# Placement of the tanh-scale step among the VectorE epilogue stages of the pipelined attention main loop

A Trainium2 kernel in raw Bass, reviewed for correctness before it was run.

## The reference

~~~python
import numpy as np
import jax
import jax.numpy as jnp
def _softmax(x, axis=-1):
    return jax.nn.softmax(x, axis=axis)
def _gelu(x):
    return jax.nn.gelu(x, approximate=True)
def _silu(x):
    return jax.nn.silu(x)
def _sigmoid(x):
    return jax.nn.sigmoid(x)
def _layernorm(x, axis=-1, eps=1e-5):
    m = jnp.mean(x, axis=axis, keepdims=True)
    v = jnp.var(x, axis=axis, keepdims=True)
    return (x - m) / jnp.sqrt(v + eps)
def _scatter_add(tgt, idx, src, axis=0):
    return tgt.at[idx].add(src)
def _segment_sum(src, seg, n):
    return jax.ops.segment_sum(src, seg, n)
kernel_name = 'mk_adj_preln_d1_adj_256_972561'
def setup_inputs(seed: int = 0):
    np.random.seed(seed)
    _w = jnp.asarray
    def _rec_inputs():
        import jax
        import jax.numpy as jnp
        _gk = jax.random.key(seed)
        x = -0.0005207 + 1.001 * jax.random.normal(jax.random.fold_in(_gk, 1), (8192, 256), jnp.float32)
        _a = jax.random.bernoulli(jax.random.fold_in(_gk, 2), 0.000976562, (8192, 8192))
        adj = _a.astype(jnp.int32)
        return x, adj
    x, adj = _rec_inputs()
    def _L0_gnn_setup():
        import jax, jax.numpy as jnp
        import numpy as np
        MIN_NORM = 1e-15
        EPS = 1e-07
        MASK_FILL = -9000000000000000.0
        def logmap0(x, c):
            K = 1.0 / c
            sqrtK = K ** 0.5
            y = x[:, 1:]
            y_norm = jnp.clip(jnp.linalg.norm(y, axis=-1, keepdims=True), MIN_NORM)
            theta = jnp.clip(x[:, :1] / sqrtK, 1.0 + EPS)
            res = sqrtK * jnp.arccosh(theta) * y / y_norm
            return jnp.concatenate([jnp.zeros_like(x[:, :1]), res], axis=1)
        def proj(x, c):
            K = 1.0 / c
            y = x[:, 1:]
            x0 = jnp.sqrt(K + jnp.sum(y * y, axis=-1, keepdims=True))
            return jnp.concatenate([x0, y], axis=1)
        def expmap0(u, c):
            K = 1.0 / c
            sqrtK = K ** 0.5
            x = u[:, 1:]
            x_norm = jnp.clip(jnp.linalg.norm(x, axis=-1, keepdims=True), MIN_NORM)
            theta = x_norm / sqrtK
            res = jnp.concatenate([sqrtK * jnp.cosh(theta), sqrtK * jnp.sinh(theta) * x / x_norm], axis=1)
            return proj(res, c)
        key = jax.random.key(seed)
        k1, k2, k3, k4, k5 = jax.random.split(key, 5)
        N, D_in, D_out = (8192, 256, 256)
        x = jax.random.normal(k1, (N, D_in), dtype=jnp.float32)
        adj = jax.random.randint(k2, (N, N), 0, 2, dtype=jnp.int32)
        W_gcn = jax.random.normal(k3, (D_in - 1, D_out - 1), dtype=jnp.float32)
        std_w = 1.414 * (2.0 / (D_out + D_out)) ** 0.5
        W_att = jax.random.normal(k4, (D_out, D_out), dtype=jnp.float32) * std_w
        std_a = 1.414 * (2.0 / (2 * D_out + 1)) ** 0.5
        a_att = jax.random.normal(k5, (2 * D_out, 1), dtype=jnp.float32) * std_a
        return {'x': x, 'adj': adj, 'k': 1, 'W_gcn': W_gcn, 'W_att': W_att, 'a_att': a_att}
    _L0_gnn_all = _L0_gnn_setup()
    _L0_gnn_in = {k: v for k, v in _L0_gnn_all.items() if k in ('W_gcn', 'W_att', 'a_att', )}
    del _L0_gnn_all
    return {
        "x": x,
        "adj": adj,
        "L0_gnn_W_gcn": _L0_gnn_in["W_gcn"],
        "L0_gnn_W_att": _L0_gnn_in["W_att"],
        "L0_gnn_a_att": _L0_gnn_in["a_att"],
    }
def reference(x, adj, L0_gnn_W_gcn, L0_gnn_W_att, L0_gnn_a_att):
    import jax
    import jax.numpy as jnp
    def _L0_gnn_ref(x, adj, k, W_gcn, W_att, a_att):
        import jax, jax.numpy as jnp
        import numpy as np
        MIN_NORM = 1e-15
        EPS = 1e-07
        MASK_FILL = -9000000000000000.0
        def logmap0(x, c):
            K = 1.0 / c
            sqrtK = K ** 0.5
            y = x[:, 1:]
            y_norm = jnp.clip(jnp.linalg.norm(y, axis=-1, keepdims=True), MIN_NORM)
            theta = jnp.clip(x[:, :1] / sqrtK, 1.0 + EPS)
            res = sqrtK * jnp.arccosh(theta) * y / y_norm
            return jnp.concatenate([jnp.zeros_like(x[:, :1]), res], axis=1)
        def proj(x, c):
            K = 1.0 / c
            y = x[:, 1:]
            x0 = jnp.sqrt(K + jnp.sum(y * y, axis=-1, keepdims=True))
            return jnp.concatenate([x0, y], axis=1)
        def expmap0(u, c):
            K = 1.0 / c
            sqrtK = K ** 0.5
            x = u[:, 1:]
            x_norm = jnp.clip(jnp.linalg.norm(x, axis=-1, keepdims=True), MIN_NORM)
            theta = x_norm / sqrtK
            res = jnp.concatenate([sqrtK * jnp.cosh(theta), sqrtK * jnp.sinh(theta) * x / x_norm], axis=1)
            return proj(res, c)
        c = float(k)
        N = x.shape[0]
        logx = logmap0(x, c)
        Wx = logx[:, 1:] @ W_gcn
        tmp = jnp.concatenate([jnp.zeros((N, 1), x.dtype), Wx], axis=1)
        fun7 = proj(expmap0(tmp, c), c)
        h_in = logmap0(fun7, c)
        h = h_in @ W_att
        F_ = h.shape[1]
        e = h @ a_att[:F_] + (h @ a_att[F_:]).T
        att = jnp.where(adj > 0, e, MASK_FILL)
        att = jax.nn.softmax(att, axis=1)
        h_prime = att @ h
        emb = jax.nn.elu(h_prime)
        emb = proj(emb, c)
        out = expmap0(jax.nn.sigmoid(logmap0(emb, c)), c)
        return out
    h = jnp.maximum(_layernorm(x, axis=-1), 0.0)
    x = x + _L0_gnn_ref(h, adj, 1, L0_gnn_W_gcn, L0_gnn_W_att, L0_gnn_a_att)
    return x
_drawn_inputs = setup_inputs
def setup_inputs(seed=0):
    import zlib
    import numpy as np
    out = dict(_drawn_inputs(seed))
    spreads = {}
    factors = {}
    for name, (base, spread) in spreads.items():
        noise = np.random.default_rng([zlib.crc32(name.encode()), seed]).standard_normal(out[name].shape)
        drawn = base * np.exp(spread * noise) if base else spread * noise
        out[name] = jnp.asarray(drawn.astype(out[name].dtype))
    for name, factor in factors.items():
        out[name] = (out[name] * factor).astype(out[name].dtype)
    return out
~~~

## The kernel before

This version passed the check below.

~~~python
import math
from contextlib import ExitStack
import concourse.bass as bass
from concourse import mybir
ALU = mybir.AluOpType
ACT = mybir.ActivationFunctionType
AX = mybir.AxisListType
F32 = mybir.dt.float32
BF16 = mybir.dt.bfloat16
F16 = mybir.dt.float16
U32 = mybir.dt.uint32
I32 = mybir.dt.int32
P = 128
QUAD = 4
B32 = P // QUAD
LN_EPS = 1e-5
NORM_FLOOR2 = 1e-30
THETA_MIN = 1.0 + 2.0 ** -23
ACOSH_MIN = math.acosh(THETA_MIN)
EXP_MASK = 0x7F800000
BETA = 2.0 ** -14
SQRT_MAGIC = float(0x1FBD1DF5)
def after(eng, sem, value):
    if not (isinstance(value, int) and value <= 0):
        eng.wait_ge(sem, value)
class Chain:
    def __init__(self, eng, sem, base):
        self.eng, self.sem, self.base, self.n = eng, sem, base, 0
    def __call__(self, ins):
        ins.then_inc(self.sem, 1)
        self.n += 1
        self.settle()
    def go(self, ins):
        ins.then_inc(self.sem, 1)
        self.n += 1
    def settle(self):
        self.eng.wait_ge(self.sem, self.base + self.n)
def gnn_kernel(nc, x, adj, w_gcn, w_att, a_att, out):
    N, D = x.shape
    DH = D // P
    NQ = N // QUAD
    TILES = N // P
    PAIRS = TILES // 2
    CHUNKS = 8
    CT = TILES // CHUNKS
    CP = CT // 2
    IB = 512
    BLOCKS = N // IB
    G32 = IB // B32
    QTR = 4
    QN = NQ // QTR
    UNITS = 2 * QTR
    UT = TILES // UNITS
    UM = UT // 2
    SLOTS = 2 * UT
    RT = IB // P
    with ExitStack() as ctx:
        def sb(name, shape, dt):
            return ctx.enter_context(nc.sbuf_tensor(name, shape, dt))
        def pb(name, shape, dt=F32):
            return ctx.enter_context(nc.psum_tensor(name, shape, dt))
        def sem(name):
            return ctx.enter_context(nc.semaphore(name))
        xz = sb("xz", [P, TILES * D], F32)
        xz_t = xz[:, :].rearrange("p (t d) -> p t d", d=D)
        LOADF = G32 * QN // 2
        NRAW = 2
        raw = [sb(f"raw{i}", [P, G32 * QN], BF16)[:, :] for i in range(NRAW)]
        raw += [xz[:, i * LOADF:(i + 1) * LOADF].bitcast(BF16) for i in range(QTR - NRAW)]
        rest = (QTR - NRAW) * LOADF
        def row_buffer(i):
            return xz[:, rest + i * RT * D:rest + (i + 1) * RT * D]
        uT = row_buffer(0).rearrange("p (h i) -> p h i", h=DH)
        hrow, *erow = [row_buffer(i).rearrange("p (k d) -> p k d", d=D) for i in (1, 2, 3)]
        xt = [row_buffer(i).rearrange("p (k d) -> p k d", d=D) for i in (4, 5)]
        gbuf = sb("gbuf", [P, TILES * 2 * D], F16)
        g = gbuf[:, :].rearrange("p (t s d) -> p t s d", s=2, d=D)
        ring = gbuf[:, 0:4 * 4 * D * 2].bitcast(F32)
        hb = [ring[:, i * 2 * D:(i + 1) * 2 * D].rearrange("p (e d) -> p e d", e=2) for i in range(2)]
        hT = [ring[:, (2 + i) * 2 * D:(3 + i) * 2 * D].rearrange("p (h e j) -> p h e j", h=DH, e=2) for i in range(2)]
        prep = gbuf[:, 4 * 4 * D * 2:4 * 4 * D * 2 + 4 * D].bitcast(F32)
        a2b, ub = prep[:, 0:D], prep[:, D:2 * D]
        mT = [sb(f"mT{i}", [P, UM, G32, B32], U32) for i in range(2)]
        ms = sb("ms", [P, SLOTS, IB], BF16)
        wg = sb("wg", [P, DH, D], F32)
        wa = sb("wa", [P, DH, D + 1], F32)
        cf = sb("cf", [P, TILES, 3], BF16)
        ident = sb("ident", [P, P], F32)
        ones = sb("ones", [P, P], F32)
        diag = sb("diag", [P, DH, P], F32)
        hmean = sb("hmean", [P, D], F32)
        junk_v = sb("junk_v", [P, 2, D], F32)
        junk_a = sb("junk_a", [P, D], F32)
        st = sb("st", [P, CT, 6], F32)
        c16 = sb("c16", [P, 8, CT], F32)
        s64 = sb("s64", [P, 16, TILES], F32)
        (rstd, nbias, q0, ny2, n2, c_, n_, a_, r_, w_, beta, gs, gr, tv, tmp64, tmp65) = [s64[:, i, :] for i in range(16)]
        sc = sb("sc", [P, 16], F32)
        e8 = sb("e8", [P, 16, 8], F32)
        acc = [[pb(f"acc{b}{h}", [P, IB]) for h in range(DH)] for b in range(2)]
        hp = [pb(f"hp{i}", [P, 512]) for i in range(2)]
        pm = pb("pm", [P, 512])
        pm2 = pb("pm2", [P, 512])
        hTp = [acc[0][i] for i in range(2)]
        zp = [acc[1][i] for i in range(2)]
        consts_set = sem("consts_set")
        ident_cleared = sem("ident_cleared")
        weights_loaded = sem("weights_loaded")
        x_loaded = [sem(f"x_loaded{c}") for c in range(CHUNKS)]
        prep_ready = sem("prep_ready")
        prep_multiplied = sem("prep_multiplied")
        var_ready = sem("var_ready")
        sd_ready = sem("sd_ready")
        stats_ready = sem("stats_ready")
        q_ready = sem("q_ready")
        h_ready = sem("h_ready")
        h_transposed = sem("h_transposed")
        hT_copied = sem("hT_copied")
        z_multiplied = sem("z_multiplied")
        z_copied = sem("z_copied")
        z_squared = sem("z_squared")
        v_step = sem("v_step")
        r_ready = sem("r_ready")
        v_chunk = sem("v_chunk")
        v_norm = sem("v_norm")
        v_root = sem("v_root")
        v_scale = sem("v_scale")
        v_sig = sem("v_sig")
        v_fin = sem("v_fin")
        a_step = sem("a_step")
        node_v = sem("node_v")
        node_a = sem("node_a")
        node_p = sem("node_p")
        w_ready = sem("w_ready")
        node_sum = sem("node_sum")
        split_high = sem("split_high")
        split = sem("split")
        g0_ready = sem("g0_ready")
        adj_loaded = [sem(f"adj_loaded{i}") for i in range(QTR)]
        is_set = sem("is_set")
        transposed = sem("transposed")
        scaled = sem("scaled")
        multiplied = sem("multiplied")
        acc_copied = sem("acc_copied")
        projected = sem("projected")
        hp_read = sem("hp_read")
        neg_ready = sem("neg_ready")
        exp_ready = sem("exp_ready")
        elu_ready = sem("elu_ready")
        elu_squared = sem("elu_squared")
        ln_arg = sem("ln_arg")
        ln_ready = sem("ln_ready")
        scale_ready = sem("scale_ready")
        tanh_ready = sem("tanh_ready")
        norm_ready = sem("norm_ready")
        cosh_ready = sem("cosh_ready")
        rows_ready = sem("rows_ready")
        xt_loaded = [sem(f"xt_loaded{i}") for i in range(2)]
        stored = [sem(f"stored{i}") for i in range(2)]
        x_nodes = x.rearrange("(a m w e) d -> a w m (e d)", a=QUAD, w=B32, e=2)
        x_rows = x.rearrange("(b k p) d -> b p k d", k=RT, p=P)
        out_rows = out.rearrange("(b k p) d -> b p k d", k=RT, p=P)
        adj_v = adj.rearrange("(b g i) (a n) -> b a i g n", g=G32, i=B32, a=QUAD)
        VCH = 10
        N_NORM, N_ROOT, N_SCALE, N_SIG, N_FIN = 16, 12, 2, 2 * 4 + 11, 4
        block = ctx.enter_context(nc.Block())
        @block.sync
        def _(sp):
            def load_x(c):
                for a in range(QUAD):
                    dst = xz_t[a * B32:(a + 1) * B32, bass.ts(c, CT), :]
                    sp.dma_start(dst.rearrange("p (m e) d -> p m (e d)", e=2),
                                 x_nodes[a, :, bass.ts(c, CP), :]).then_inc(x_loaded[c], 16)
            load_x(0)
            sp.wait_ge(consts_set, 4)
            sp.dma_start(wg[1:P, 0, 0:D - 1], w_gcn[0:P - 1, :]).then_inc(weights_loaded, 16)
            sp.dma_start(wg[:, 1, 0:D - 1], w_gcn[P - 1:D - 1, :]).then_inc(weights_loaded, 16)
            sp.dma_start(wa[:, 0, 0:D], w_att[1:P + 1, :]).then_inc(weights_loaded, 16)
            sp.dma_start(wa[0:P - 1, 1, 0:D], w_att[P + 1:D, :]).then_inc(weights_loaded, 16)
            sp.dma_start(a2b[:, :], a_att[D:2 * D, :].rearrange("d o -> o d").to_broadcast([P, D])).then_inc(weights_loaded, 16)
            for c in range(1, CHUNKS):
                load_x(c)
            sp.wait_ge(split, TILES)
            def load_rows(j, b):
                sp.dma_start(xt[b][:, :, :], x_rows[j, :, :, :]).then_inc(xt_loaded[b], 16)
            def store_rows(j, b):
                sp.wait_ge(rows_ready, j + 1)
                sp.dma_start(out_rows[j, :, :, :], xt[b][:, :, :]).then_inc(stored[b], 16)
            load_rows(0, 0)
            load_rows(1, 1)
            with sp.Fori(0, BLOCKS // 2 - 1) as k:
                for b in range(2):
                    store_rows(2 * k + b, b)
                    sp.wait_ge(stored[b], 16 * (k + 1))
                    load_rows(2 * k + 2 + b, b)
            for b in range(2):
                store_rows(BLOCKS - 2 + b, b)
            for b in range(2):
                sp.wait_ge(stored[b], 16 * (BLOCKS // 2))
        @block.gpsimd
        def _(pool):
            pool.memset(ident[:, :], 0.0).then_inc(ident_cleared, 1)
            pool.wait_ge(ident_cleared, 1)
            pool.affine_select(out=ident[:, :], in_=ident[:, :], compare_op=ALU.not_equal, fill=1.0, base=0,
                               pattern=[[-1, P]], channel_multiplier=1).then_inc(consts_set, 1)
            pool.memset(ones[:, :], 1.0).then_inc(consts_set, 1)
            def load_adj(ib, q):
                for a in range(QUAD):
                    dst = raw[q][a * B32:(a + 1) * B32, :].rearrange("p (g n) -> p g n", g=G32)
                    pool.dma_start(dst, adj_v[ib, a, :, :, q * QN:(q + 1) * QN]).then_inc(adj_loaded[q], 16)
            pool.wait_ge(x_loaded[CHUNKS // 2], 16 * QUAD)
            for q in range(NRAW):
                load_adj(0, q)
            for q in range(NRAW):
                pool.wait_ge(adj_loaded[q], 16 * QUAD)
                pool.tensor_scalar(raw[q], raw[q], 0.0, None, ALU.is_gt).then_inc(is_set, 1)
            for q in range(NRAW, QTR):
                pool.wait_ge(split, (q - NRAW + 1) * (TILES // QTR))
                load_adj(0, q)
            with pool.Fori(1, BLOCKS) as ib:
                for q in range(QTR):
                    pool.wait_ge(transposed, ib * UNITS + (2 * (q + 1) - UNITS))
                    load_adj(ib, q)
        @block.scalar
        def _(act):
            def deviation(c):
                act.wait_ge(var_ready, c + 1)
                act.activation(c16[:, 5, :], c16[:, 4, :], ACT.Sqrt).then_inc(sd_ready, 1)
            def h_tiles(n, k):
                after(act, h_transposed, n - 1)
                after(act, a_step, 2 * (n - 1))
                for e in range(2):
                    t = 2 * n + e
                    act.activation(hb[k % 2][:, e, :], xz_t[:, t, :], ACT.Relu,
                                   bias=nbias[:, t:t + 1], scale=rstd[:, t:t + 1]).then_inc(h_ready, 1)
            def h_square(n, k):
                act.wait_ge(h_ready, 2 * n + 2)
                for t in (2 * n, 2 * n + 1):
                    after(act, a_step, t)
                    act.activation(junk_a[:, 0:D - 1], hb[k % 2][:, t % 2, 1:D], ACT.Square,
                                   accum_out=ny2[:, t:t + 1]).then_inc(a_step, 1)
            def hT_copy(n, k):
                act.wait_ge(h_transposed, n + 1)
                after(act, z_multiplied, n - 1)
                act.activation(hT[k % 2], hTp[k % 2][:, :].rearrange("p (h e j) -> p h e j", h=DH, e=2),
                               ACT.Copy).then_inc(hT_copied, 1)
            def node_chunk(c, last=False):
                for k in range(CP):
                    n = c * CP + k
                    if k == CP - 1 and not last:
                        act.wait_ge(stats_ready, c + 2)
                    if not (last and k == CP - 1):
                        h_tiles(n + 1, k + 1)
                    h_square(n, k)
                    if k == 1 and not last:
                        deviation(c + 1)
                    hT_copy(n, k)
            deviation(0)
            act.wait_ge(stats_ready, 1)
            h_tiles(0, 0)
            for c in range(CHUNKS):
                node_chunk(c, last=(c == CHUNKS - 1))
            act.wait_ge(node_v, 1)
            act.activation(tmp64, tmp64, ACT.Sqrt).then_inc(node_a, 1)
            act.activation(ny2, ny2, ACT.Sqrt).then_inc(node_a, 1)
            act.activation(n_, n2, ACT.Sqrt).then_inc(node_a, 1)
            act.wait_ge(node_v, 2)
            act.activation(c_, c_, ACT.Ln).then_inc(node_a, 1)
            act.wait_ge(node_v, 5)
            act.activation(w_, tv, ACT.Exp, bias=sc[:, 4:5]).then_inc(node_a, 1)
            act.wait_ge(w_ready, 1)
            def scale_unit(ib, u):
                n = ib * UNITS + u
                act.wait_ge(transposed, n + 1)
                if not (isinstance(ib, int) and ib == 0 and u < 2):
                    act.wait_ge(multiplied, (n - 1) * UT)
                mv = mT[u % 2][:, :, :, :].bitcast(BF16)
                for j in range(UT):
                    src = mv[:, j // 2, :, :].rearrange("p g (i e) -> p (g i) e", e=2)[:, :, j % 2]
                    act.activation(ms[:, (u % 2) * UT + j, :], src, ACT.Copy,
                                   scale=beta[:, u * UT + j:u * UT + j + 1]).then_inc(scaled, 1)
            def exp_rows(j, b):
                for k in range(RT):
                    act.wait_ge(neg_ready, j * RT + (k + 1))
                    act.activation(erow[b][:, k, :], erow[b][:, k, :], ACT.Exp).then_inc(exp_ready, 1)
            def square_rows(j, b):
                for k in range(RT):
                    act.wait_ge(elu_ready, j * RT + (k + 1))
                    after(act, elu_squared, j * RT + k)
                    act.activation(junk_a[:, 0:D - 1], hrow[:, k, 1:D], ACT.Square,
                                   accum_out=e8[:, 0, k:k + 1]).then_inc(elu_squared, 1)
            def ln_rows(j, b):
                act.wait_ge(ln_arg, j + 1)
                act.activation(e8[:, 5, 0:RT], e8[:, 5, 0:RT], ACT.Ln).then_inc(ln_ready, 1)
            def tanh_rows(j, b):
                act.wait_ge(scale_ready, j + 1)
                for k in range(RT):
                    act.activation(erow[b][:, k, :], hrow[:, k, :], ACT.Tanh,
                                   scale=e8[:, 6, k:k + 1]).then_inc(tanh_ready, 1)
            def cosh_rows(j, b):
                act.wait_ge(norm_ready, j + 1)
                act.activation(e8[:, 10, 0:RT], e8[:, 8, 0:RT], ACT.Exp).then_inc(cosh_ready, 1)
            early = {5: exp_rows, 7: square_rows}
            late = {2: ln_rows, 3: tanh_rows, 5: cosh_rows}
            def main(ib, b, prev, prev2):
                for u in range(UNITS):
                    scale_unit(ib, u)
                    if prev2 and u in late:
                        late[u](ib - 2, b)
                    if prev and u in early:
                        early[u](ib - 1, 1 - b)
            main(0, 0, False, False)
            main(1, 1, True, False)
            with act.Fori(0, BLOCKS // 2 - 1) as k:
                for b in range(2):
                    main(2 * k + 2 + b, b, True, True)
            for j, fs in ((BLOCKS - 2, late), (BLOCKS - 1, early), (BLOCKS - 1, late)):
                for f in fs.values():
                    f(j, j % 2)
        @block.tensor
        def _(pe):
            pe.wait_ge(consts_set, 4)
            pe.wait_ge(prep_ready, 1)
            for h in range(DH):
                pe.matmul(pm[:, h * P:(h + 1) * P], ones[:, :], diag[:, h, :], start=True, stop=True)\
                  .then_inc(prep_multiplied, 1)
            def turn(n, k):
                pe.wait_ge(h_ready, 2 * n + 2)
                after(pe, hT_copied, n - 1)
                for h in range(DH):
                    for e in range(2):
                        i = pe.transpose(hTp[k % 2][:, (h * 2 + e) * P:(h * 2 + e + 1) * P],
                                         hb[k % 2][:, e, h * P:(h + 1) * P], ident[:, :])
                i.then_inc(h_transposed, 1)
            def mult(n, k):
                pe.wait_ge(hT_copied, n + 1)
                after(pe, z_copied, n - 1)
                for e in range(2):
                    for h in range(DH):
                        i = pe.matmul(zp[k % 2][:, e * D:(e + 1) * D], hT[k % 2][:, h, e, :], wg[:, h, :],
                                      start=(h == 0), stop=(h == DH - 1))
                i.then_inc(z_multiplied, 1)
            def node_chunk(c, last=False):
                for k in range(CP):
                    if not (last and k == CP - 1):
                        turn(c * CP + k + 1, k + 1)
                    mult(c * CP + k, k)
            turn(0, 0)
            pe.wait_ge(prep_ready, 2)
            for c in range(CHUNKS):
                node_chunk(c, last=(c == CHUNKS - 1))
            pe.wait_ge(node_v, 3)
            pe.transpose(pm2[0:2, 0:P], sc[:, 0:2], ident[:, :]).then_inc(node_p, 1)
            pe.wait_ge(node_v, 4)
            pe.matmul(pm2[:, P:P + 2], ones[0:2, :], sc[0:2, 6:8], start=True, stop=True).then_inc(node_p, 1)
            def multiply(ib, b, u, first):
                for j in range(UT):
                    t = u * UT + j
                    if first:
                        pe.wait_ge(split, t + 1)
                    pe.wait_ge(scaled, ib * TILES + (t + 1))
                    for h in range(DH):
                        for part in range(2):
                            i = pe.matmul(acc[b][h][:, :], g[:, t, part, h * P:(h + 1) * P], ms[:, t % SLOTS, :],
                                          start=(t == 0 and part == 0), stop=(t == TILES - 1 and part == 1))
                    i.then_inc(multiplied, 1)
                    if first:
                        for h in range(DH):
                            for part in range(2):
                                i = pe.matmul((pm, pm2)[h][:, 0:3], g[:, t, part, h * P:(h + 1) * P], cf[:, t, :],
                                              start=(t == 0 and part == 0), stop=(t == TILES - 1 and part == 1))
                        i.then_inc(node_sum, 1)
            def project(j, ks):
                pe.wait_ge(acc_copied, (j + 1) * DH)
                for k in ks:
                    if not (isinstance(j, int) and j == 0 and k < 2):
                        pe.wait_ge(hp_read, j * RT + (k - 1))
                    for h in range(DH):
                        i = pe.matmul(hp[k % 2][:, 0:D + 1], uT[:, h, k * P:(k + 1) * P], wa[:, h, :],
                                      start=(h == 0), stop=(h == DH - 1))
                    i.then_inc(projected, 1)
            def main(ib, b, prev):
                for u in range(UNITS):
                    if u == 0 and not (isinstance(ib, int) and ib < 2):
                        pe.wait_ge(acc_copied, (ib - 1) * DH)
                    multiply(ib, b, u, isinstance(ib, int) and ib == 0)
                    if prev and u == 1:
                        if isinstance(ib, int) and ib == 1:
                            pe.wait_ge(node_v, 6)
                            for h in range(DH):
                                i = pe.matmul(pm[:, D:2 * D], diag[:, h, :], wa[:, h, 0:D],
                                              start=(h == 0), stop=(h == DH - 1))
                            i.then_inc(node_p, 1)
                        project(ib - 1, (0, 1))
                    if prev and u == 4:
                        project(ib - 1, (2, 3))
            pe.wait_ge(g0_ready, 1)
            main(0, 0, False)
            main(1, 1, True)
            with pe.Fori(0, BLOCKS // 2 - 1) as k:
                for b in range(2):
                    main(2 * k + 2 + b, b, True)
            project(BLOCKS - 1, range(RT))
        @block.vector
        def _(dve):
            step = Chain(dve, v_step, 0)
            dve.memset(wg[:, :, :], 0.0).then_inc(consts_set, 1)
            step(dve.memset(wa[:, :, :], 0.0))
            dve.wait_ge(consts_set, 3)
            dve.tensor_copy(wa[:, 1, D:D + 1], ident[:, P - 1:P]).then_inc(consts_set, 1)
            def fold_weights():
                dve.wait_ge(weights_loaded, 16 * 5)
                for h in range(DH):
                    step(dve.scalar_tensor_tensor(out=junk_v[:, h, :], in0=wa[:, h, 0:D], scalar=1.0, in1=a2b[:, :],
                                                  op0=ALU.mult, op1=ALU.mult, accum_out=sc[:, 8 + h:9 + h]))
                dve.wait_ge(consts_set, 4)
                dve.tensor_scalar(diag[:, 0, :], ident[:, :], sc[:, 8:9], None, ALU.mult)
                dve.tensor_scalar(diag[:, 1, :], ident[:, :], sc[:, 9:10], None, ALU.mult).then_inc(prep_ready, 1)
                dve.wait_ge(prep_multiplied, DH)
                step(dve.tensor_copy(ub[:, :], pm[:, 0:D]))
                for h in range(DH):
                    step(dve.scalar_tensor_tensor(out=junk_v[:, h, 0:D - 1], in0=wg[:, h, 0:D - 1], scalar=1.0,
                                                  in1=ub[:, 0:D - 1], op0=ALU.mult, op1=ALU.mult,
                                                  accum_out=wg[:, h, D - 1:D]))
                dve.sem_inc(prep_ready, 1)
            s, d, cv, v, ve, sd = [c16[:, i, :] for i in range(6)]
            own = Chain(dve, v_chunk, 0)
            def statistics(c, ts):
                for t in ts:
                    i = dve.bn_stats(st[:, t, :], xz_t[:, c * CT + t, :])
                own.go(i)
            def mean_parts():
                own.settle()
                dve.tensor_tensor(s, st[:, :, 1], st[:, :, 4], ALU.add)
                dve.tensor_tensor(d, st[:, :, 1], st[:, :, 4], ALU.subtract)
                own.go(dve.tensor_tensor(cv, st[:, :, 2], st[:, :, 5], ALU.add))
            def mean_square():
                own.settle()
                own.go(dve.scalar_tensor_tensor(out=v, in0=d, scalar=0.25, in1=d, op0=ALU.mult, op1=ALU.mult))
            def variance():
                own.settle()
                own.go(dve.scalar_tensor_tensor(out=v, in0=cv, scalar=1.0 / D, in1=v, op0=ALU.mult, op1=ALU.add))
            def variance_eps():
                own.settle()
                dve.tensor_scalar(ve, v, LN_EPS, None, ALU.add).then_inc(var_ready, 1)
            def scale(c):
                dve.wait_ge(sd_ready, c + 1)
                own.go(dve.reciprocal(rstd[:, c * CT:(c + 1) * CT], sd))
            def bias(c):
                own.settle()
                cols = slice(c * CT, (c + 1) * CT)
                dve.scalar_tensor_tensor(out=nbias[:, cols], in0=s, scalar=-0.5, in1=rstd[:, cols],
                                         op0=ALU.mult, op1=ALU.mult).then_inc(stats_ready, 1)
                own.go(dve.tensor_tensor(q0[:, cols], xz_t[:, cols, 0], rstd[:, cols], ALU.mult))
            def time_shift(c):
                cols = slice(c * CT, (c + 1) * CT)
                own.settle()
                dve.wait_ge(stats_ready, c + 1)
                own.go(dve.tensor_tensor(q0[:, cols], q0[:, cols], nbias[:, cols], ALU.add))
            def time_clip(c):
                cols = slice(c * CT, (c + 1) * CT)
                own.settle()
                dve.tensor_scalar(q0[:, cols], q0[:, cols], THETA_MIN, None, ALU.max).then_inc(q_ready, 1)
            def z_copy(n, k):
                dve.wait_ge(z_multiplied, n + 1)
                dve.tensor_scalar(xz_t[:, 2 * n:2 * n + 2, :], zp[k % 2][:, :].rearrange("p (t d) -> p t d", d=D),
                                  1.0, None, ALU.mult).then_inc(z_copied, 1)
            def z_square(t):
                dve.wait_ge(z_copied, t // 2 + 1)
                after(dve, z_squared, t - 1)
                dve.scalar_tensor_tensor(out=junk_v[:, t % 2, 0:D - 1], in0=xz_t[:, t, 0:D - 1], scalar=1.0,
                                         in1=xz_t[:, t, 0:D - 1], op0=ALU.mult, op1=ALU.mult,
                                         accum_out=n2[:, t:t + 1]).then_inc(z_squared, 1)
            dve.wait_ge(x_loaded[0], 16 * QUAD)
            statistics(0, range(CT))
            mean_parts()
            mean_square()
            variance()
            variance_eps()
            scale(0)
            bias(0)
            time_shift(0)
            time_clip(0)
            fold_weights()
            dve.wait_ge(x_loaded[1], 16 * QUAD)
            statistics(1, range(CT))
            mean_parts()
            mean_square()
            variance()
            variance_eps()
            for c in range(CHUNKS):
                for k in range(CP):
                    n = c * CP + k
                    one = c < CHUNKS - 1
                    two = c < CHUNKS - 2
                    z_copy(n, k)
                    if k == 1 and one:
                        bias(c + 1)
                    if k == 0 and two:
                        dve.wait_ge(x_loaded[c + 2], 16 * QUAD)
                        statistics(c + 2, range(0, 2))
                    if k == 1 and two:
                        statistics(c + 2, range(4, 6))
                    if k == 2 and two:
                        mean_parts()
                    if k == 3 and two:
                        variance_eps()
                    z_square(2 * n)
                    if k == 1 and one:
                        time_shift(c + 1)
                    if k == 0 and two:
                        statistics(c + 2, range(2, 4))
                    if k == 1 and two:
                        statistics(c + 2, range(6, CT))
                    if k == 2 and two:
                        mean_square()
                    z_square(2 * n + 1)
                    if k == 0 and one:
                        scale(c + 1)
                    if k == 1 and one:
                        time_clip(c + 1)
                    if k == 2 and two:
                        variance()
            def turn_unit(ib, u):
                n = ib * UNITS + u
                q = u // 2
                if u % 2 == 0:
                    if not (isinstance(ib, int) and ib == 0 and q < NRAW):
                        dve.wait_ge(adj_loaded[q], (ib + 1) * (16 * QUAD))
                        dve.tensor_scalar(raw[q], raw[q], 0.0, None, ALU.is_gt).then_inc(is_set, 1)
                    dve.wait_ge(is_set, ib * QTR + (q + 1))
                if not (isinstance(ib, int) and ib == 0 and u < 2):
                    dve.wait_ge(scaled, (n - 1) * UT)
                src = raw[q].bitcast(U32).rearrange("p (g h m w) -> p h m g w", h=2, m=UM, w=B32)
                dve.transpose(mT[u % 2][:, :, :, :], src[:, u % 2]).then_inc(transposed, 1)
            dve.wait_ge(z_squared, TILES)
            dve.wait_ge(a_step, TILES)
            dve.wait_ge(q_ready, CHUNKS)
            step(dve.tensor_scalar(tmp65, q0, 1.0, None, ALU.subtract))
            step(dve.scalar_tensor_tensor(out=tmp64, in0=q0, scalar=1.0, in1=tmp65, op0=ALU.add, op1=ALU.mult))
            step(dve.tensor_scalar(ny2, ny2, NORM_FLOOR2, None, ALU.max))
            dve.tensor_scalar(n2, n2, NORM_FLOOR2, None, ALU.max).then_inc(node_v, 1)
            dve.wait_ge(node_a, 3)
            dve.tensor_tensor(c_, q0, tmp64, ALU.add).then_inc(node_v, 1)
            step(dve.reciprocal(tmp65, ny2))
            step(dve.reciprocal(tmp64, n_))
            dve.wait_ge(node_a, 4)
            step(dve.scalar_tensor_tensor(out=c_, in0=c_, scalar=ACOSH_MIN, in1=tmp65, op0=ALU.max, op1=ALU.mult))
            step(dve.tensor_tensor(a_, c_, n_, ALU.mult))
            step(dve.tensor_scalar(a_, a_, ACOSH_MIN, None, ALU.max))
            step(dve.tensor_tensor(r_, a_, tmp64, ALU.mult))
            dve.tensor_tensor(tv, r_, xz_t[:, :, D - 1], ALU.mult).then_inc(r_ready, 1)
            dve.wait_ge(r_ready, 1)
            step(dve.tensor_reduce(sc[:, 0:1], tv, AX.X, ALU.max))
            step(dve.tensor_reduce(sc[:, 1:2], tv, AX.X, ALU.min))
            dve.tensor_scalar(sc[:, 1:2], sc[:, 1:2], -1.0, None, ALU.mult).then_inc(node_v, 1)
            turn_unit(0, 0)
            dve.wait_ge(node_p, 1)
            step(dve.tensor_reduce(sc[0:2, 2:3], pm2[0:2, 0:P], AX.X, ALU.max))
            dve.tensor_scalar(sc[0:2, 6:8], ident[0:2, 0:2], sc[0:2, 2:3], None, ALU.mult).then_inc(node_v, 1)
            dve.wait_ge(node_p, 2)
            dve.tensor_scalar(sc[:, 4:5], pm2[:, P:P + 1], -1.0, None, ALU.mult).then_inc(node_v, 1)
            turn_unit(0, 1)
            dve.wait_ge(node_a, 5)
            step(dve.scalar_tensor_tensor(out=tmp64, in0=a_, scalar=1.0, in1=w_, op0=ALU.max, op1=ALU.mult))
            step(dve.tensor_scalar(tmp64.bitcast(I32), tmp64.bitcast(I32), EXP_MASK, None, ALU.bitwise_and))
            step(dve.tensor_scalar(beta, tmp64, BETA, None, ALU.mult))
            step(dve.reciprocal(tmp65, beta))
            step(dve.tensor_tensor(gs, w_, tmp65, ALU.mult))
            dve.tensor_tensor(gr, gs, r_, ALU.mult).then_inc(w_ready, 1)
            step(dve.reciprocal(xz_t[:, :, D - 1], r_))
            step(dve.reciprocal(tmp65, gs))
            step(dve.tensor_copy(cf[:, :, 0], tmp65))
            step(dve.tensor_tensor(tmp65, tmp65, cf[:, :, 0], ALU.subtract))
            step(dve.tensor_copy(cf[:, :, 1], tmp65))
            dve.tensor_tensor(cf[:, :, 2], tmp65, cf[:, :, 1], ALU.subtract).then_inc(g0_ready, 1)
            dve.wait_ge(w_ready, 1)
            def split_tiles(u):
                for t in range(u * UT, (u + 1) * UT):
                    dve.tensor_scalar(g[:, t, 0, :], xz_t[:, t, :], gr[:, t:t + 1], None, ALU.mult)\
                       .then_inc(split_high, 1)
                for t in range(u * UT, (u + 1) * UT):
                    dve.wait_ge(split_high, t + 1)
                    dve.scalar_tensor_tensor(out=g[:, t, 1, :], in0=xz_t[:, t, :], scalar=gr[:, t:t + 1],
                                             in1=g[:, t, 0, :], op0=ALU.mult, op1=ALU.subtract).then_inc(split, 1)
            def root(own, dst, arg, half):
                dve.tensor_scalar(dst.bitcast(I32), arg.bitcast(I32), 0.5, SQRT_MAGIC, ALU.mult, ALU.add)
                own(dve.tensor_scalar(half, arg, 0.5, None, ALU.mult))
                rec = e8[:, 15, 0:dst.shape[1]]
                for _ in range(3):
                    own(dve.reciprocal(rec, dst))
                    own(dve.tensor_tensor(rec, rec, half, ALU.mult))
                    own(dve.scalar_tensor_tensor(out=dst, in0=dst, scalar=0.5, in1=rec, op0=ALU.mult, op1=ALU.add))
            def copy_acc(j, b):
                dve.wait_ge(multiplied, (j + 1) * TILES)
                after(dve, projected, j * RT)
                for h in range(DH):
                    dve.tensor_copy(uT[:, h, :], acc[b][h][:, :]).then_inc(acc_copied, 1)
            def normalise(j, b, ks):
                own = Chain(dve, v_norm, j * N_NORM + 4 * ks[0])
                for k in ks:
                    dve.wait_ge(projected, j * RT + (k + 1))
                    after(dve, tanh_ready, j * RT)
                    empty, den, rden = [e8[:, i, k:k + 1] for i in (1, 2, 3)]
                    own(dve.tensor_scalar(empty, hp[k % 2][:, D:D + 1], 0.0, None, ALU.is_equal))
                    own(dve.tensor_tensor(den, hp[k % 2][:, D:D + 1], empty, ALU.add))
                    own(dve.reciprocal(rden, den))
                    dve.scalar_tensor_tensor(out=hrow[:, k, :], in0=hmean[:, :], scalar=empty,
                                             in1=hp[k % 2][:, 0:D], op0=ALU.mult, op1=ALU.add).then_inc(hp_read, 1)
                    dve.wait_ge(hp_read, j * RT + (k + 1))
                    dve.tensor_scalar(erow[b][:, k, :], hrow[:, k, :], rden, 0.0, ALU.mult, ALU.min)\
                       .then_inc(neg_ready, 1)
                    own(dve.tensor_scalar(hrow[:, k, :], hrow[:, k, :], rden, 0.0, ALU.mult, ALU.max))
                assert own.n == 4 * len(ks)
            def elu(j, b):
                for k in range(RT):
                    dve.wait_ge(exp_ready, j * RT + (k + 1))
                    dve.scalar_tensor_tensor(out=hrow[:, k, :], in0=erow[b][:, k, :], scalar=-1.0, in1=hrow[:, k, :],
                                             op0=ALU.add, op1=ALU.add).then_inc(elu_ready, 1)
            def elu_norm(j):
                own = Chain(dve, v_root, j * N_ROOT)
                dve.wait_ge(elu_squared, (j + 1) * RT)
                own(dve.tensor_scalar(e8[:, 4, 0:RT], e8[:, 0, 0:RT], NORM_FLOOR2, None, ALU.max))
                own(dve.tensor_scalar(e8[:, 4, RT:2 * RT], e8[:, 0, 0:RT], 1.0, None, ALU.add))
                root(own, e8[:, 7, :], e8[:, 4, :], e8[:, 11, :])
                dve.tensor_tensor(e8[:, 5, 0:RT], e8[:, 7, 0:RT], e8[:, 7, RT:2 * RT], ALU.add).then_inc(ln_arg, 1)
                assert own.n == N_ROOT
            def tanh_scale(j):
                own = Chain(dve, v_scale, j * N_SCALE)
                own(dve.reciprocal(e8[:, 11, 0:RT], e8[:, 7, 0:RT]))
                own(dve.tensor_scalar(e8[:, 11, 0:RT], e8[:, 11, 0:RT], 0.5, None, ALU.mult))
                dve.wait_ge(ln_ready, j + 1)
                dve.scalar_tensor_tensor(out=e8[:, 6, 0:RT], in0=e8[:, 5, 0:RT], scalar=ACOSH_MIN,
                                         in1=e8[:, 11, 0:RT], op0=ALU.max, op1=ALU.mult).then_inc(scale_ready, 1)
                assert own.n == N_SCALE
            def sigmoid(j, b):
                own = Chain(dve, v_sig, j * N_SIG)
                for k in range(RT):
                    dve.wait_ge(tanh_ready, j * RT + (k + 1))
                    own(dve.tensor_scalar(erow[b][:, k, :], erow[b][:, k, :], 0.5, 0.5, ALU.mult, ALU.add))
                    own(dve.scalar_tensor_tensor(out=junk_v[:, k % 2, 0:D - 1], in0=erow[b][:, k, 1:D], scalar=1.0,
                                                 in1=erow[b][:, k, 1:D], op0=ALU.mult, op1=ALU.mult,
                                                 accum_out=e8[:, 9, k:k + 1]))
                own(dve.tensor_scalar(e8[:, 9, 0:RT], e8[:, 9, 0:RT], NORM_FLOOR2, None, ALU.max))
                root(own, e8[:, 8, 0:RT], e8[:, 9, 0:RT], e8[:, 14, 0:RT])
                dve.reciprocal(e8[:, 14, 0:RT], e8[:, 8, 0:RT]).then_inc(norm_ready, 1)
                assert own.n == N_SIG
            def finish(j, pair, b):
                own = Chain(dve, v_fin, j * N_FIN)
                dve.wait_ge(norm_ready, j + 1)
                dve.wait_ge(cosh_ready, j + 1)
                dve.wait_ge(xt_loaded[b], (pair + 1) * 16)
                ex, inv, sh, ch, rn = [e8[:, i, 0:RT] for i in (10, 11, 12, 13, 14)]
                own(dve.reciprocal(inv, ex))
                own(dve.tensor_tensor(sh, ex, inv, ALU.subtract))
                own(dve.tensor_tensor(ch, ex, inv, ALU.add))
                own(dve.scalar_tensor_tensor(out=sh, in0=sh, scalar=0.5, in1=rn, op0=ALU.mult, op1=ALU.mult))
                for k in range(RT):
                    dve.scalar_tensor_tensor(out=xt[b][:, k, 1:D], in0=erow[b][:, k, 1:D], scalar=sh[:, k:k + 1],
                                             in1=xt[b][:, k, 1:D], op0=ALU.mult, op1=ALU.add)
                dve.scalar_tensor_tensor(out=xt[b][:, :, 0], in0=ch, scalar=0.5, in1=xt[b][:, :, 0],
                                         op0=ALU.mult, op1=ALU.add).then_inc(rows_ready, 1)
                assert own.n == N_FIN
            def mean_row():
                dve.wait_ge(node_sum, TILES)
                step(dve.tensor_reduce(sc[:, 10:11], pm[:, 0:3], AX.X, ALU.add))
                step(dve.tensor_reduce(sc[:, 11:12], pm2[:, 0:3], AX.X, ALU.add))
                dve.tensor_scalar(diag[:, 0, :], ones[:, :], sc[:, 10:11], 1.0 / N, ALU.mult, ALU.mult)
                dve.tensor_scalar(diag[:, 1, :], ones[:, :], sc[:, 11:12], 1.0 / N, ALU.mult, ALU.mult)\
                   .then_inc(node_v, 1)
            def main(ib, pair, b, prev, prev2):
                for u in range(UNITS):
                    turn_unit(ib, u)
                    if isinstance(ib, int) and ib == 1 and u == 3:
                        mean_row()
                    if isinstance(ib, int) and ib == 1 and u == 4:
                        dve.wait_ge(node_p, 3)
                        step(dve.tensor_copy(hmean[:, :], pm[:, D:2 * D]))
                    if prev2 and u == 1:
                        elu_norm(ib - 2)
                    if prev2 and u == 3:
                        tanh_scale(ib - 2)
                    if prev and u == 3:
                        copy_acc(ib - 1, 1 - b)
                    if prev and u == 4:
                        normalise(ib - 1, 1 - b, (0, 1))
                    if prev2 and u == 5:
                        sigmoid(ib - 2, b)
                    if prev and u == 6:
                        normalise(ib - 1, 1 - b, (2, 3))
                    if prev and u == 7:
                        elu(ib - 1, 1 - b)
                    if prev2 and u == 7:
                        finish(ib - 2, pair - 1, b)
            for u in range(UNITS):
                split_tiles(u)
                if u >= 2:
                    turn_unit(0, u)
            dve.wait_ge(split, TILES)
            main(1, 0, 1, True, False)
            with dve.Fori(0, BLOCKS // 2 - 1) as k:
                for b in range(2):
                    main(2 * k + 2 + b, k + 1, b, True, True)
            j = BLOCKS - 2
            elu_norm(j)
            tanh_scale(j)
            sigmoid(j, 0)
            finish(j, j // 2, 0)
            j = BLOCKS - 1
            copy_acc(j, 1)
            normalise(j, 1, (0, 1))
            normalise(j, 1, (2, 3))
            elu(j, 1)
            elu_norm(j)
            tanh_scale(j)
            sigmoid(j, 1)
            finish(j, j // 2, 1)
_INS = ["x", "adj", "L0_gnn_W_gcn", "L0_gnn_W_att", "L0_gnn_a_att"]
def kernel(**inputs):
    import numpy as _np
    import concourse.bacc as _bacc
    from concourse import mybir as _mybir
    from concourse.bass_utils import run_bass_kernel_spmd as _run
    nc = _bacc.Bacc("TRN2", target_bir_lowering=False, num_devices=1)
    arrays, args = {}, []
    for name in _INS:
        a = _np.ascontiguousarray(inputs[name])
        arrays[f"in_{name}"] = a
        args.append(nc.dram_tensor(f"in_{name}", a.shape, _mybir.dt.from_np(a.dtype), kind="ExternalInput").ap())
    args.append(nc.dram_tensor("out_rows", inputs["x"].shape, _mybir.dt.float32, kind="ExternalOutput").ap())
    gnn_kernel(nc, *args)
    r = _run(nc, [arrays], core_ids=[0])
    return r.results[0]["out_rows"]
~~~

## The change

The main loop overlaps the attention matmuls of row block `ib` with two epilogue stages: block `ib - 1` is projected, normalised and passed through ELU, while block `ib - 2` goes through its norm, logarithm, tanh, sigmoid and final residual. This version moves VectorE's small `tanh_scale(ib - 2)` step from unit 3, ahead of the accumulator copy, to unit 4, after the first half of `normalise(ib - 1)`. The accumulator copy and the first normalisation then start sooner, and ScalarE's `Ln` has more time to finish before VectorE needs it.

~~~diff
--- before.py
+++ after.py
@@ -677,14 +677,14 @@
                         dve.wait_ge(node_p, 3)
                         step(dve.tensor_copy(hmean[:, :], pm[:, D:2 * D]))
                     if prev2 and u == 1:
                         elu_norm(ib - 2)
-                    if prev2 and u == 3:
-                        tanh_scale(ib - 2)
                     if prev and u == 3:
                         copy_acc(ib - 1, 1 - b)
                     if prev and u == 4:
                         normalise(ib - 1, 1 - b, (0, 1))
+                    if prev2 and u == 4:
+                        tanh_scale(ib - 2)
                     if prev2 and u == 5:
                         sigmoid(ib - 2, b)
                     if prev and u == 6:
                         normalise(ib - 1, 1 - b, (2, 3))
~~~

## The check

The check is the build for the chip, then a run in the instruction-level simulator with its race detector on. The run must end, and the outputs must be finite and agree with the reference within bounds. The ways it can end:

A. it passes
B. a data race: two accesses to the same memory (SBUF, PSUM or DRAM) that nothing orders, a PSUM bank conflict among them
C. a semaphore race: a wait that different increments can meet, or an increment or clear that is not ordered with a wait and can change what the wait sees
D. deadlock or hang: instructions wait on each other for ever, whether the build finds the cycle, the simulator stops, or the run times out
E. NaN or inf turns up in an output or on the way
F. wrong values: finite, but they differ from the reference by more than the check allows
G. a read of memory that was never written or still holds another tile's data, or an access out of bounds
H. the build refuses the kernel: no space, an operand or instruction that the hardware rules do not allow, or a check of the builder such as low-precision accumulation
I. the chip stops the program with an error

## The review, before the run

Sizes: `BLOCKS` = 16, `UNITS` = 8, `UT` = 8, `TILES` = 64, `RT` = 4, `DH` = 2. Only VectorE's program order changes. No operand, semaphore or increment count changes, so the question is whether a wait now stands ahead of the work that satisfies it.

**`hrow`, least trusted.** There is one `hrow` for all blocks.
- `normalise(j)` writes `hrow[:, k, :]`.
- ScalarE's `tanh_rows(j - 1)` reads it: `act.activation(erow[b][:, k, :], hrow[:, k, :], ACT.Tanh, scale=e8[:, 6, k:k + 1])`.
- The guard in `normalise` is `after(dve, tanh_ready, j * RT)`. Called with `j = ib - 1`, it needs all four tanh activations of every block through `ib - 2`.
- `tanh_rows(ib - 2)` opens with `act.wait_ge(scale_ready, j + 1)`, here `scale_ready >= ib - 1`.
- The only increment of `scale_ready` is the last instruction of `tanh_scale(ib - 2)`, on VectorE.

Before the change, `tanh_scale(ib - 2)` ran at u == 3 and `normalise(ib - 1, 1 - b, (0, 1))` at u == 4. Now both run at u == 4 with `normalise` first. VectorE waits for tanh, tanh waits for the scale, and the scale is behind VectorE's wait. The Trainium skill's PSUM page states that VectorE's queue is strict FIFO, so the later step cannot overtake the wait.

**First trip with numbers.** `main(1, 0, 1, True, False)` is safe. There `normalise(0)` has `j * RT` = 0, `after` emits no wait, and `prev2` is False. The loop then starts with `ib` = 2.
- u = 1: `elu_norm(0)` needs `elu_squared >= 4`. Block 1's u = 7 work, `elu(0)` and `square_rows(0)`, supplies it. `ln_arg` reaches 1.
- u = 2: ScalarE runs `ln_rows(0)`, so `ln_ready` = 1.
- u = 3: VectorE runs `copy_acc(1, 1)`, taking `acc_copied` to 4. PE, waiting in `project(1, (0, 1))`, proceeds. `hp_read` is already 4, so `projected` reaches 6.
- u = 3, ScalarE: `scale_unit(2, 3)` takes `scaled` to 160. `tanh_rows(0)` then waits for `scale_ready >= 1`, and the value is 0.
- u = 4, VectorE: `turn_unit(2, 4)` has n = 20, needs `scaled >= 152` and passes, so `transposed` = 21. `normalise(1, 1, (0, 1))` gets `projected >= 5`, then waits for `tanh_ready >= 4`, and the value is 0. In the loop `j` is symbolic, so `after` does emit this wait.

The rest stops too. PE needs `scaled >= 161` for unit 4 of block 2. GpSimd needs `transposed >= 22` to load quarter 2 of block 3. SP waits for `rows_ready >= 1`. No engine can raise `scale_ready` or `tanh_ready`.

**Checked and safe**
- `e8`: `normalise` uses rows 1–3 and `tanh_scale` uses 6, 7, 11 and reads 5. The swap overlaps nothing.
- `v_scale` and `v_norm`: each `Chain` has its own semaphore and base, so the counts of 2 and 16 per block still hold.
- `hp` reuse: `hp_read` still orders PE's writes after VectorE's reads. `acc` reuse is still guarded by `acc_copied`.
- `mT` and `ms`: the `scaled` and `multiplied` waits are untouched.
- Drain after the loop: `tanh_scale(j)` for block 14 precedes `normalise(15)`, so the order is right there, but control never arrives.
- Numerics, shapes and initialisation are those of the passing version. No race appears before the stall, because the `hrow` guard is still in place.

Chances: A 2%, B 1%, C 1%, D 94%, E 0.5%, F 0.5%, G 0.5%, H 0.5%, I 0%.

Forecast: D.

## The result

The version deadlocked.

~~~text
DeadlockException: Deadlock detected!
simulate(): machine quiescent with 18 timeline(s) still parked — deadlock:
  core 0 I-2847: parked on DeviceAcquire { device: Engine { engine: PE, component: WAIT_STAGE }, role: OTHER, parts: DeviceParts { mask: 65535, mode: 0 } }
  core 0 I-2847: parked on SemWait { wait: SyncWait { sync_type: semaphore, id: 146, ant_name: Some("scaled"), wait_mode: sem_ge_reg, wait_value: None, wait_reg: Some("PE_tmp_2844") }, receive_overhead_ns: 29 }
  core 0 I-2848: parked on DeviceAcquire { device: Engine { engine: PE, component: WAIT_STAGE }, role: OTHER, parts: DeviceParts { mask: 65535, mode: 0 } }
  core 0 I-2849: parked on DeviceAcquire { device: Engine { engine: PE, component: WAIT_STAGE }, role: OTHER, parts: DeviceParts { mask: 65535, mode: 0 } }
  core 0 I-2850: parked on DeviceAcquire { device: Engine { engine: PE, component: WAIT_STAGE }, role: OTHER, parts: DeviceParts { mask: 65535, mode: 0 } }
  core 0 I-2852: parked on DeviceAcquire { device: Engine { engine: PE, component: WAIT_STAGE }, role: OTHER, parts: DeviceParts { mask: 65535, mode: 0 } }
  core 0 I-4581: parked on SemWait { wait: SyncWait { sync_type: semaphore, id: 158, ant_name: Some("tanh_ready"), wait_mode: sem_ge_reg, wait_value: None, wait_reg: Some("DVE_tmp_4488") }, receive_overhead_ns: 7 }
  core 0 I-5434: parked on SemWait { wait: SyncWait { sync_type: semaphore, id: 161, ant_name: Some("rows_ready"), wait_mode: sem_ge_reg, wait_value: None, wait_reg: Some("SP_tmp_100") }, receive_overhead_ns: 0 }
  core 0 I-5448: parked on SemWait { wait: SyncWait { sync_type: semaphore, id: 145, ant_name: Some("transposed"), wait_mode: sem_ge_reg, wait_value: None, wait_reg: Some("Pool_tmp_226") }, receive_overhead_ns: 8 }
  core 0 I-5475: parked on DeviceAcquire { device: Engine { engine: DVE, component: WAIT_STAGE }, role: OTHER, parts: DeviceParts { mask: 65535, mode: 0 } }
  core 0 I-935: parked on SemWait { wait: SyncWait { sync_type: semaphore, id: 157, ant_name: Some("scale_ready"), wait_mode: sem_ge_reg, wait_value: None, wait_reg: Some("Activation_tmp_916") }, receive_overhead_ns: 8 }
  core 0 I-936: parked on DeviceAcquire { device: Engine { engine: Activation, component: WAIT_STAGE }, role: OTHER, parts: DeviceParts { mask: 65535, mode: 0 } }
  core 0 I-937: parked on DeviceAcquire { device: Engine { engine: Activation, component: WAIT_STAGE }, role: OTHER, parts: DeviceParts { mask: 65535, mode: 0 } }
  core 0 I-938: parked on DeviceAcquire { device: Engine { engine: Activation, component: WAIT_STAGE }, role: OTHER, parts: DeviceParts { mask: 65535, mode: 0 } }
[cut]
~~~

## The repair

A later version passed the same check. Against the failing version:

~~~diff
--- before.py
+++ after.py
@@ -680,10 +680,10 @@
                         elu_norm(ib - 2)
                     if prev and u == 3:
                         copy_acc(ib - 1, 1 - b)
+                    if prev2 and u == 3:
+                        tanh_scale(ib - 2)
                     if prev and u == 4:
                         normalise(ib - 1, 1 - b, (0, 1))
-                    if prev2 and u == 4:
-                        tanh_scale(ib - 2)
                     if prev2 and u == 5:
                         sigmoid(ib - 2, b)
                     if prev and u == 6:
~~~

## Why

**The fault.** In VectorE's `main`, the change moved `tanh_scale(ib - 2)` below `normalise(ib - 1, 1 - b, (0, 1))`, both now at `u == 4`. `normalise` contains a wait that only `tanh_scale` can lead to satisfying.

**Code order.**
- VectorE, u = 4: first `dve.wait_ge(projected, j * RT + (k + 1))` and `after(dve, tanh_ready, j * RT)` inside `normalise`, then later `tanh_scale`. The last instruction of `tanh_scale` carries `.then_inc(scale_ready, 1)`, the only increment of that semaphore.
- ScalarE, u = 3: `tanh_rows` begins with `act.wait_ge(scale_ready, j + 1)`. The Tanh activations, which carry `.then_inc(tanh_ready, 1)`, come after it.

So VectorE's earlier wait needs an increment that ScalarE makes after its own wait. That wait needs an increment that VectorE makes only later in its program.

**First trip, by count.**
- `main(1, 0, 1, True, False)` is harmless: `j` is the integer 0, so `after` emits nothing, and `prev2` is False.
- In the loop, `ib` starts at 2. `normalise` gets j = 1 and needs `tanh_ready` at 4, the four row tiles of block 0. `tanh_rows(0)` needs `scale_ready` at 1. Both semaphores are 0.
- The `tanh_ready` wait exists because `hrow` is one buffer: `normalise` of block 1 overwrites what block 0's Tanh reads.

**The tool's message.** The printed lines name one semaphore wait per engine, and all five fit.
- The wait on `tanh_ready` takes its threshold from `DVE_tmp_4488`, and the wait on `scale_ready` from `Activation_tmp_916`. These two close the cycle.
- PE waits on `scaled`: ScalarE stopped after `scale_unit(2, 3)`, which left it at 160, and the next multiplication needs 161.
- GpSimd waits on `transposed`: it stands at 21, and the load of quarter 2 for block 3 needs 22.
- SP waits on `rows_ready`, which needs the first `finish`.

The last three are consequences. The `DeviceAcquire` lines show instructions parked for an engine's wait stage; `I-2847` stands both there and at the `scaled` wait.

**The repair.** It moves the `tanh_scale(ib - 2)` call back to u = 3, ahead of `normalise(ib - 1, 1 - b, (0, 1))`. VectorE then raises `scale_ready` before it waits for `tanh_ready`, so ScalarE can run the Tanh activations and the cycle is gone. This is a cure: no wait or semaphore was removed or weakened, and the `hrow` guard still stands.

The repair does not restore the earlier passing order exactly. `copy_acc(ib - 1, 1 - b)` now precedes `tanh_scale` within u = 3. That part of the change has nothing to do with the fault: `copy_acc` waits for `multiplied` at `ib * TILES` and `projected` at `(ib - 1) * RT`, neither of which depends on block `ib - 2`'s tanh. The repaired version passed with that order.

Deleting `after(dve, tanh_ready, j * RT)` would also break the cycle, but in this order `normalise` would overwrite the first two row tiles of `hrow` before the older block's Tanh has read them (not run).

**Not settled.** The waits are of mode `sem_ge_reg` and the message prints no values, so the trip and the counts come from the code alone. The list is cut after 14 of 18 timelines.

## On a chip

It would hang a chip as well. The two waits have no other source of increments in the code, and the Trainium skill's page on PSUM calls the ScalarE and VectorE queues strict FIFO, so the later `tanh_scale` cannot pass the wait. The page on debugging hangs lists unsatisfiable semaphore waits as a cause of kernel hangs; no chip run is shown.

## The review in hindsight

The review was right in letter and cause. The deciding step was to ask why `normalise` waits at all: it started from the single `hrow`, followed the guard `after(dve, tanh_ready, j * RT)` to `tanh_rows`, and from there to the only increment of `scale_ready`. Set beside the new order in `main`, that chain closes on itself.

It also evaluated the guard in both of its forms. For `j` = 0 in `main(1, ...)` the wait vanishes; with a symbolic `j` in the loop it is emitted. That placed the stall at `ib` = 2 instead of in the trip before.

Its predictions for the other engines, `scaled >= 161`, `transposed >= 22` and `rows_ready >= 1`, name the same semaphores as the message; the values are not printed there. No real flaw shows in the argument.

## What to carry to other kernels

When a step is moved later within one engine's program and no semaphore changes, list every wait the step has been moved past. Follow each wait to the engine that satisfies it and see whether that engine is itself waiting, directly or through other engines, for the moved step. Guards that protect a reused buffer across pipeline stages deserve attention first, because they tie a new block's write to the completion of an older block. Check the first steady-state trip separately, since prologue trips may leave such waits out.
